# A change to a kernel

A Trainium2 kernel in raw Bass. Each change is traced through the code before it is run; then its result is given, and at the end why.

## The inputs

From the reference program:

~~~python
kernel_name = 'mk_early_fusion_d1_tok_img768_r4_9bf861'
~~~

The reference program's inputs, by name, type and shape:

~~~text
x: float32 [64, 3, 224, 224]
txt: float32 [64, 128, 192]
L0_tok_ln_w: float32 [768]
L0_tok_ln_b: float32 [768]
L0_tok_W: float32 [768, 192]
L0_tok_b: float32 [192]
L0_tok_pos_emd: float32 [1, 196, 192]
L0_attn_A_log: float32 [192, 16]
L0_attn_W_bc: float32 [32, 192]
L0_attn_b_bc: float32 [32]
L0_attn_W_1: float32 [1, 192]
L0_attn_b_1: float32 [1]
L0_attn_W_d: float32 [192, 1]
L0_attn_b_d: float32 [192]
L0_ffn_Wg: float32 [128, 192]
L0_ffn_e_bias: float32 [128]
L0_ffn_W_gate_up: float32 [128, 192, 928]
L0_ffn_W_down: float32 [128, 464, 192]
L0_ffn_Wsg: float32 [192, 928]
L0_ffn_Wsu: float32 [192, 928]
L0_ffn_Wsd: float32 [928, 192]
~~~

## The kernel

This version passes the check below. Parts that the changes do not touch are left out, as marked.

~~~python
from contextlib import ExitStack
import concourse.bass as bass
from concourse import mybir
F32 = mybir.dt.float32
BF16 = mybir.dt.bfloat16
U32 = mybir.dt.uint32
ALU = mybir.AluOpType
ACT = mybir.ActivationFunctionType
AX = mybir.AxisListType
B, L, D, N = 64, 324, 192, 16
IMG, TXT = 196, 128
PATCH, PC = 768, 6
ROWS = (98, 98, 128)
OFF = (0, 98, 196)
PAIRS = B // 2
T_ALL = B * L
LO, HI = 128, D - 128
E, CAP, TOPK = 128, 192, 6
HID, HC = 464, 116
NF = HID // HC
SHID = 928
NJ = SHID // HC
HALF = CAP // 2
SCALE = 2.5
EPS = 1e-5
BIG = 3.0e38
XW = D + 2
class Turn:
    def __init__(self, v, p, h):
        self.v, self.p, self.h = v, p, h
    @classmethod
    def fixed(cls, n):
        return cls(n, n % 2, n // 2)
    def plus(self, k):
        return Turn(self.v + k, (self.p + k) % 2, self.h + (self.p + k) // 2)
def wait(eng, sem, value):
    if not (isinstance(value, int) and value <= 0):
        eng.wait_ge(sem, value)
def schedule(engine):
    at = []
    def put(piece, lag, k, **steps):
        if engine in steps:
            at.append((steps[engine], len(at), (piece, lag, k)))
    for n in range(N):
        b, lag = 2 * (n - 2) + 1, 0
        if b < 0:
            b, lag = b + 32, -1
        put("fill_b", lag, n, pe=b, act=b + 1, pool=b + 2)
        d, lag = (2 * n - 1.5, 0) if n else (30.5, -1)
        put("decay", lag, n, act=d + 0.3)
        put("scan", 0, n, dve=2 * n)
        put("fill_c", 0, n, pe=2 * n, dve=2 * n + 1.2, pool=2 * n + 2)
    for k in range(3):
        put("down_a", 3, k, pe=0.1 + 2 * k)
        put("down", 3, k, pe=1.1 + 2 * k, dve=2.1 + 2 * k)
        put("store_out", 3, k, sp=2.6 + 2 * k)
        put("resid", 1, k, pe=4.9 + 1.8 * k, dve=5.7 + 1.8 * k)
        put("x2_turn", 1, k, pe=15.2 + 1.1 * k, act=16.2 + 1.1 * k)
        put("x1_turn", -1, k, pe=18.2 + 1.1 * k, act=19.2 + 1.1 * k)
        put("step_size", -1, k, pe=25.2 + k, act=26.2 + k)
    put("load_x", -2, 0, sp=1.5)
    put("load_txt", -1, 0, sp=14)
    put("ln2_stats", 1, 0, dve=10.3, act=11.3)
    put("ln2_apply", 1, 0, dve=12.3, act=13)
    put("emb_scale", -1, 0, dve=11.1)
    put("ln1_stats", -1, 0, dve=12.4, act=13.4)
    put("ln1_apply", -1, 0, dve=14.4, act=15.4)
    for k in range(2):
        put("gate", 1, k, pe=22.1 + k, act=23.3 + k)
        put("emb_a", -2, k, pe=8.5 + 6 * k, act=7.5 + 5.2 * k)
# ... lines 71 to 87 left out
SCHEDULE = {engine: schedule(engine) for engine in ("pe", "act", "dve", "pool", "sp")}
WORK, SUMS = 0, 1
BANK = {"resid": WORK, "x2_turn": WORK, "gate": WORK, "count": WORK, "x1_turn": WORK, "bc_values": WORK, "step_size": WORK, "find": WORK,
        "down": SUMS, "emb": SUMS}
FIRST_BODY, LOOP_FROM, LOOP_TO, LAST_BODY = -2, 3, 29, PAIRS + 2
def pieces(engine, i):
    return [x for x in SCHEDULE[engine] if (PAIRS - 1 if x[0] in ("find_a", "find") else 0) <= i - x[1] < PAIRS]
def bank_uses(i):
    return [sum(BANK.get(kind) == bank for kind, _, _ in pieces("pe", i)) for bank in (WORK, SUMS)]
def use_number(i, before):
    def use(piece, k, ago=0):
        bank = BANK[piece]
        same = [(x[0], x[2]) for x in pieces("pe", i - ago) if BANK.get(x[0]) == bank]
        return before[bank] - (len(same) if ago else 0) + same.index((piece, k)) + 1
    return use
def run_bodies(eng, engine, body):
    before = [0, 0]
# ... lines 105 to 107 left out
        before = add(bank_uses(i), 1)
# ... lines 109 to 114 left out
    before = add(steady, LOOP_TO - LOOP_FROM)
    for i in range(LOOP_TO, LAST_BODY + 1):
        body(Turn.fixed(i), pieces(engine, i), use_number(i, before))
        before = add(bank_uses(i), 1)
def build(nc, a, out):
    dram_x = nc.dram_tensor("token_rows", (T_ALL + CAP, XW), F32).ap()
    dram_cnt = nc.dram_tensor("running_counts", (E * B, L), F32).ap()
    with ExitStack() as outer:
        ident = outer.enter_context(nc.sbuf_tensor("ident", [128, 128], F32))
        found = tuple(outer.enter_context(nc.sbuf_tensor(name, [HALF, 2, E], F32)) for name in ("base", "row"))
        with ExitStack() as ctx:
            phase1(nc, ctx, a, out, dram_x, dram_cnt, ident, found)
        with ExitStack() as ctx:
            phase2(nc, ctx, a, out, dram_x, dram_cnt, ident, found)
class Buffers:
    def __init__(self, nc, ctx, ident, found):
        sb = lambda name, shape, dt=F32: ctx.enter_context(nc.sbuf_tensor(name, shape, dt))
# ... lines 132 to 151 left out
        self.ws_d = sb("ws_d", [HC, NJ, D])
        two = lambda name, shape, dt=F32, n=2: [sb(f"{name}{p}", shape, dt) for p in range(n)]
        self.x_in = sb("x_in", [128, 2, PC, IMG])
        self.x_sq = sb("x_sq", [128, PC, IMG])
        self.emb = sb("emb", [ROWS[0], 2, 2, 196])
        self.h = two("h", [128, 2, 3, D])
        self.h2 = two("h2_", [128, 2, 3, D])
        self.xn = sb("xn", [128, 2, 3, LO])
        self.xm = two("xm", [128, 3, 2, HI])
        self.x2 = sb("x2", [128, 2, 3, XW])
        self.moments = two("moments", [128, 6, 6])
        self.mean_var = two("mean_var", [128, 6, 2])
        self.xf = sb("xf", [128, 3, L])
        self.x2f = two("x2f", [128, 3, L])
        self.delta = two("delta", [128, 3, L])
        self.du = two("du", [128, 3, L])
        self.soft = sb("soft", [128, 3, L])
        self.bcv = sb("bcv", [32, 3, L])[:]
        self.mid_part = sb("mid_part", [32, 3, L], BF16)
        self.parts = two("parts", [96, 3, L], BF16)
        self.decay = two("decay", [128, 3, L])
        self.b_wide = two("b_wide", [128, 3, L])
        self.state = two("state", [128, 3, L], n=4)
        self.y = two("y", [128, 3, L])
        self.th = sb("th", [HC, 2, L])
        self.ag = sb("ag", [HC, 2, L])
        self.inter = sb("inter", [HC, NJ, 2, L])
        self.gt = sb("gt", [128, 6, E])
        self.ch = sb("ch", [128, 6, E])
        self.mask = sb("mask", [128, 6, E], BF16)
        self.top8 = sb("top8", [128, 6, 8])
        self.stat = sb("stat", [128, 3, 6, 6])
        self.cnt = sb("cnt", [E, 2 * L])
        self.run = sb("run", [E, 1])
        self.ps = ctx.enter_context(nc.psum_tensor("ps", [128, 8, 512], F32))
def prepare(nc, ctx, a, out, dram_x, b):
    sem = lambda name: ctx.enter_context(nc.semaphore(name))
    counted, filled, made, loaded, prepared = sem("counted"), sem("filled"), sem("made"), sem("loaded"), sem("prepared")
    mean_full, bias_full, a_exp, padded = sem("mean_full"), sem("bias_full"), sem("a_exp"), sem("padded")
    with ExitStack() as tmp:
        sb = lambda name, shape, dt=F32: tmp.enter_context(nc.sbuf_tensor(name, shape, dt))
# ... lines 193 to 199 left out
        zero_tiles = [b.ident[:], b.ident_bf[:], b.pick[:], b.wbc[:], b.wg[:, 1:3], b.ws_g[:, 1:3], b.ws_u[:, 1:3], b.zeros[:],
                      b.gt[:], b.x2[:, :, :, D:XW], b.run[:], b.stat[:], b.block_of[:], *(t[:, :, 0:2, :] for t in (*b.h, *b.h2)),
                      *(t[:, :, 0:1] for t in b.decay)]
        loads = [
            (w_raw, a["w_tok"]), (ln_w, a["ln_w"]), (ln_b, a["ln_b"]), (b_tok, a["b_tok"].broadcast_to([ROWS[0], D])),
# ... lines 205 to 227 left out
        with nc.Block() as block:
            @block.gpsimd
            def _(pool):
                nc.gpsimd.iota(slot_int, [[1, CAP]], base=0, channel_multiplier=0).then_inc(counted, 1)
                nc.gpsimd.iota(lane_int, [[0, 1]], base=0, channel_multiplier=B).then_inc(counted, 1)
                pool.wait_ge(filled, len(zero_tiles))
                for tile in (b.ident, b.ident_bf):
                    nc.gpsimd.affine_select(out=tile[:], in_=tile[:], compare_op=ALU.not_equal, fill=1.0, base=0,
                                            pattern=[[-1, 128]], channel_multiplier=1).then_inc(made, 1)
                for part in range(3):
                    pool.wait_ge(made, 2 + part)
                    rows = b.pick[32 * part:32 * part + 32, :]
                    nc.gpsimd.affine_select(out=rows, in_=rows, compare_op=ALU.not_equal, fill=1.0, base=0,
                                            pattern=[[-1, 32]], channel_multiplier=1).then_inc(made, 1)
                pool.wait_ge(made, 5)
            @block.sync
            def _(sp):
                sp.wait_ge(filled, len(zero_tiles))
                for to, source in loads[0::2]:
                    sp.dma_start(to, source).then_inc(loaded, 16)
                for k in range(2):
                    rows = slice(T_ALL + HALF * k, T_ALL + HALF * k + HALF)
                    sp.dma_start(dram_x[rows], b.zeros[0:HALF, 0:XW]).then_inc(padded, 16)
                    sp.dma_start(out[rows], b.zeros[0:HALF, 0:D]).then_inc(padded, 16)
                sp.wait_ge(padded, 64)
            @block.vector
            def _(dve):
                done = [0]
                def step(ins):
                    done[0] += 1
                    ins.then_inc(prepared, 1)
                    dve.wait_ge(prepared, done[0])
# ... lines 260 to 268 left out
                for c in range(PC):
                    step(nc.vector.tensor_scalar(b.w_tok[:, c, 0:D], w_raw[:, c, :], ln_w[:, c:c + 1], None, ALU.mult))
                for c in range(PC):
                    step(nc.vector.tensor_scalar(b.xf[:].rearrange("p a b -> p (a b)")[:, 128 * c:128 * c + 128],
                                                 b.ones[:], ln_b[:, c:c + 1], None, ALU.mult))
                dve.wait_ge(mean_full, 1)
                step(nc.vector.tensor_tensor(b.w_tok[:, :, 0:D], b.w_tok[:, :, 0:D],
# ... lines 276 to 284 left out
                dve.wait_ge(a_exp, 1)
                step(nc.vector.tensor_scalar(b.a_neg[:], b.a_neg[:], -1.0, None, ALU.mult))
                step(nc.vector.scalar_tensor_tensor(b.bd[:], b.wd[:], b1, b.bd[:], ALU.mult, ALU.add))
                step(nc.vector.tensor_scalar(b.ws_d[:], b.ws_d[:], 0.5, None, ALU.mult))
            @block.scalar
            def _(act):
                act.wait_ge(filled, len(zero_tiles))
                for to, source in loads[1::2]:
                    act.dma_start(to, source).then_inc(loaded, 16)
                act.wait_ge(loaded, 16 * len(loads))
                nc.scalar.activation(b.a_neg[:], b.a_neg[:], ACT.Exp).then_inc(a_exp, 1)
            @block.tensor
            def _(pe):
                pe.wait_ge(prepared, 3 + PC)
                for c in range(PC):
                    mm = nc.tensor.matmul(b.ps[:, 0, 0:D], mean_w, b.w_tok[:, c, 0:D], start=(c == 0), stop=(c == PC - 1))
                mm.then_inc(mean_full, 1)
                pe.wait_ge(prepared, 3 + 2 * PC)
                for c in range(PC):
                    wide = b.xf[:].rearrange("p a b -> p (a b)")[:, 128 * c:128 * c + ROWS[0]]
                    mm = nc.tensor.matmul(b.ps[0:ROWS[0], 1, 0:D], wide, w_raw[:, c, :], start=(c == 0), stop=(c == PC - 1))
                mm.then_inc(bias_full, 1)
def phase1(nc, ctx, a, out, dram_x, dram_cnt, ident, found):
    b = Buffers(nc, ctx, ident, found)
    prepare(nc, ctx, a, out, dram_x, b)
    sem = lambda name: ctx.enter_context(nc.semaphore(name))
    ps, stat = b.ps, b.stat
    flat = ps[:].rearrange("p b c -> p (b c)")
    b_bank, c_bank = 0, 2 * 512
    gu_ps = ps[0:HC, 4:6, 0:L]
    work, sums = ps[:, 6, :], ps[:, 7, :]
    x_loaded, sq_ready, sq_used = sem("x_loaded"), sem("sq_ready"), sem("sq_used")
    txt_loaded = [sem(f"txt_loaded{p}") for p in range(2)]
    work_full, work_free = sem("work_full"), sem("work_free")
    sums_full, sums_free = sem("sums_full"), sem("sums_free")
    emb_var, emb_log, emb_r0, emb_done = sem("emb_var"), sem("emb_log"), sem("emb_r0"), sem("emb_done")
    ln_var = [sem(f"ln{k}_var") for k in (1, 2)]
    ln_log = [sem(f"ln{k}_log") for k in (1, 2)]
    ln_r0 = [sem(f"ln{k}_r0") for k in (1, 2)]
    ln_scale = [sem(f"ln{k}_scale") for k in (1, 2)]
    ln_done = [sem(f"ln{k}_done") for k in (1, 2)]
    parts_ready = sem("parts_ready")
    soft_abs, soft_exp, soft_ready, du_ready = sem("soft_abs"), sem("soft_exp"), sem("soft_ready"), sem("du_ready")
    decay_ready, scan_done = sem("decay_ready"), sem("scan_done")
    b_full, b_copied, input_ready = sem("b_full"), sem("b_copied"), sem("input_ready")
    c_full, c_used, y_added = sem("c_full"), sem("c_used"), sem("y_added")
    resid_done = sem("resid_done")
    mask_ready, factor_ready, cnt_ready = sem("mask_ready"), sem("factor_ready"), sem("cnt_ready")
    block_step, find_ready = sem("block_step"), sem("find_ready")
    g_full, th_ready, g_used = sem("g_full"), sem("th_ready"), sem("g_used")
    u_full, inter_ready, out_ready = sem("u_full"), sem("inter_ready"), sem("out_ready")
    out_stored = [[sem(f"out_stored{p}{k}") for k in range(3)] for p in range(2)]
    rows_stored, cnt_stored = sem("rows_stored"), sem("cnt_stored")
    waited = sem("waited")
    LINKS = {"emb": 7, "ln1": 5, "ln2": 5, "bc": 4, "soft": 1, "choose": 5, "weigh": 4}
    chains = {k: sem(f"chain_{k}") for k in LINKS}
    class Chain:
        def __init__(self, eng, name, t, start=0):
            self.eng, self.sem, self.base, self.n = eng, chains[name], LINKS[name] * t.v, start
        def __call__(self, ins, alone=False):
            self.n += 1
            ins.then_inc(self.sem, 1)
            self.eng.wait_ge(self.sem, self.base + self.n)
            if alone:
                self.eng.sem_inc(waited, 1)
    def token_rows(dram, t, k):
        return dram[bass.ds(t.v * (2 * L), 2 * L)].rearrange("(b r) d -> r b d", b=2)[OFF[k]:OFF[k] + ROWS[k]]
    with nc.Block() as block:
        @block.sync
        def _(sp):
            def body(i, todo, use):
                for kind, lag, k in todo:
                    t = i.plus(-lag)
                    if kind == "load_x":
                        wait(sp, emb_var, t.v)
                        sp.dma_start(b.x_in[:], a["x"][bass.ds(t.v * 2, 2)].rearrange("b p c t -> p b c t")).then_inc(x_loaded, 16)
                    elif kind == "load_txt":
                        wait(sp, resid_done, t.v - 1)
                        sp.dma_start(b.h[t.p][:, :, 2, :], a["txt"][bass.ds(t.v * 2, 2)].rearrange("b r d -> r b d")).then_inc(txt_loaded[t.p], 16)
                    elif kind == "store_out":
                        sp.wait_ge(sums_free, use("down", k))
                        sp.dma_start(token_rows(out, t, k), b.h2[t.p][0:ROWS[k], :, k, :]).then_inc(out_stored[t.p][k], 16)
                    elif kind == "store_mid":
                        sp.wait_ge(factor_ready, t.v + 1)
                        for c in range(3):
                            sp.dma_start(token_rows(dram_x, t, c), b.x2[0:ROWS[c], :, c, :]).then_inc(rows_stored, 16)
                        sp.wait_ge(cnt_ready, t.v + 1)
                        sp.dma_start(dram_cnt.rearrange("(e b) l -> e b l", e=E)[:, bass.ds(t.v * 2, 2), :],
                                     b.cnt[:].rearrange("e (b l) -> e b l", b=2)).then_inc(cnt_stored, 16)
            run_bodies(sp, "sp", body)
            for p in range(2):
                for k in range(3):
                    sp.wait_ge(out_stored[p][k], 16 * PAIRS // 2)
            sp.wait_ge(rows_stored, 48 * PAIRS)
            sp.wait_ge(cnt_stored, 16 * PAIRS)
        @block.gpsimd
        def _(pool):
            def body(i, todo, use):
                for kind, lag, n in todo:
                    t = i.plus(-lag)
                    if kind == "fill_b":
                        if n == 0:
                            pool.wait_ge(du_ready, t.v + 1)
                        pool.wait_ge(b_copied, N * t.v + n + 1)
                        wait(pool, y_added, 15 * t.v + (max(n - 4, 1) if n >= 4 else n - 3))
                        nc.gpsimd.tensor_tensor(b.state[n % 4][:], b.du[t.p][:], b.b_wide[n % 2][:], ALU.mult).then_inc(input_ready, 1)
                    elif kind == "fill_c" and n > 0:
                        pool.wait_ge(c_used, N * t.v + n + 1)
                        y = b.y[t.p][:]
                        if n == 1:
                            wait(pool, resid_done, t.v - 1)
                            nc.gpsimd.tensor_tensor(y, b.state[0][:], b.state[1][:], ALU.add).then_inc(y_added, 1)
                        else:
                            pool.wait_ge(y_added, 15 * t.v + n - 1)
                            nc.gpsimd.tensor_tensor(y, y, b.state[n % 4][:], ALU.add).then_inc(y_added, 1)
            run_bodies(pool, "pool", body)
        @block.scalar
        def _(act):
            def rsqrt_guess(m, rows, cols, var_sem, log_sem, out_sem, t):
                act.wait_ge(var_sem, t.v + 1)
                nc.scalar.activation(stat[0:rows, m, 5, 0:cols], stat[0:rows, m, 4, 0:cols], ACT.Ln).then_inc(log_sem, 1)
                act.wait_ge(log_sem, t.v + 1)
                nc.scalar.activation(stat[0:rows, m, 5, 0:cols], stat[0:rows, m, 5, 0:cols], ACT.Exp, scale=-0.5).then_inc(out_sem, 1)
            def body(i, todo, use):
                for kind, lag, k in todo:
                    t = i.plus(-lag)
                    if kind == "decay":
                        if k == 0:
                            act.wait_ge(du_ready, t.v + 1)
                        wait(act, scan_done, N * t.v + k - 1)
                        to = b.decay[k % 2]
                        nc.scalar.activation(to[:, 0:2, 1:L], b.delta[t.p][:, 0:2, 1:L], ACT.Exp, scale=b.a_neg[:, 0, k:k + 1])
                        nc.scalar.activation(to[:, 2, 1:L], b.delta[t.p][:, 2, 1:L], ACT.Exp, scale=b.a_neg[:, 1, k:k + 1]).then_inc(decay_ready, 1)
                    elif kind == "fill_b":
                        act.wait_ge(b_full, N * t.v + k + 1)
                        wait(act, input_ready, N * t.v + k - 1)
                        nc.scalar.activation(b.b_wide[k % 2][:].rearrange("p a t -> p (a t)"), flat[:, b_bank:b_bank + 3 * L], ACT.Copy).then_inc(b_copied, 1)
                    elif kind == "emb_a":
                        act.wait_ge(x_loaded, 16 * t.v + 16)
                        wait(act, sq_used, 2 * t.v + k)
                        nc.scalar.activation(b.x_sq[:], b.x_in[:, k], ACT.Square).then_inc(sq_ready, 1)
                    elif kind == "emb":
                        act.wait_ge(sums_full, use(kind, k))
                        if k == 0:
                            wait(act, emb_done, t.v)
                        nc.scalar.activation(b.emb[:, k].rearrange("p a b -> p (a b)"), sums[0:ROWS[0], 0:392], ACT.Copy).then_inc(sums_free, 1)
                    elif kind == "emb_stats":
                        rsqrt_guess(0, ROWS[0], 4, emb_var, emb_log, emb_r0, t)
                    elif kind in ("ln1_stats", "ln2_stats"):
                        m = int(kind[2]) - 1
                        rsqrt_guess(m + 1, 128, 6, ln_var[m], ln_log[m], ln_r0[m], t)
                    elif kind in ("ln1_apply", "ln2_apply"):
                        m = int(kind[2]) - 1
                        act.wait_ge(ln_scale[m], t.v + 1)
                        if m == 0:
                            wait(act, du_ready, t.v)
                            source, to, width = b.h[t.p], b.xn, LO
                        else:
                            wait(act, cnt_ready, t.v)
                            wait(act, rows_stored, 48 * t.v)
# ... lines 445 to 452 left out
                    elif kind == "x1_turn":
                        act.wait_ge(work_full, use(kind, k))
                        if k == 0:
                            wait(act, du_ready, t.v)
                        nc.scalar.activation(b.xf[:, k, :], work[:, 0:L], ACT.Copy).then_inc(work_free, 1)
                    elif kind == "x2_turn":
                        act.wait_ge(work_full, use(kind, k))
                        if k == 0:
                            wait(act, u_full, 2 * NJ * (t.v - 1))
                        nc.scalar.activation(b.x2f[t.p][:, k, :], work[:, 0:L], ACT.Copy).then_inc(work_free, 1)
                    elif kind == "bc_values":
                        act.wait_ge(work_full, use(kind, k))
                        wait(act, parts_ready, t.v)
                        nc.scalar.activation(b.bcv[:, 0, :], work[0:32, 0:L], ACT.Identity, bias=b.bc_bias[:, 0:1])
                        nc.scalar.activation(b.bcv[:, 1, :], work[32:64, 0:L], ACT.Identity, bias=b.bc_bias[:, 1:2])
                        nc.scalar.activation(b.bcv[:, 2, :], work[64:96, 0:L], ACT.Copy).then_inc(work_free, 1)
                    elif kind == "step_size":
                        col = 1 if k == 2 else 0
                        act.wait_ge(work_full, use(kind, k))
                        if k == 0:
                            wait(act, du_ready, t.v)
                            wait(act, decay_ready, N * (t.v - 1))
                        scale, bias = b.wd[:, col:col + 1], b.bd[:, col:col + 1]
# ... lines 476 to 486 left out
                        nc.scalar.activation(b.gt[0:98, 3 * k:3 * k + 2, :], work[0:98, 0:256].rearrange("p (k e) -> p k e", k=2), ACT.Tanh, scale=0.5)
                        nc.scalar.activation(b.gt[:, 3 * k + 2, :], work[:, 256:384], ACT.Tanh, scale=0.5).then_inc(work_free, 1)
                    elif kind == "up_g":
                        act.wait_ge(g_full, 2 * NJ * t.v + k + 1)
                        wait(act, g_used, 2 * NJ * t.v + k - 1)
                        nc.scalar.activation(b.th[:, k % 2], gu_ps[:, k % 2], ACT.Tanh, scale=0.5).then_inc(th_ready, 1)
            run_bodies(act, "act", body)
        @block.vector
        def _(dve):
            def newton(m, rows, cols, link):
                s = stat[0:rows, m, :, 0:cols]
                link(nc.vector.tensor_tensor(s[:, 0, :], s[:, 5, :], s[:, 5, :], ALU.mult))
                link(nc.vector.scalar_tensor_tensor(s[:, 1, :], s[:, 0, :], -0.5, s[:, 4, :], ALU.mult, ALU.mult))
                link(nc.vector.scalar_tensor_tensor(s[:, 3, :], s[:, 1, :], 1.5, s[:, 5, :], ALU.add, ALU.mult))
                return s[:, 3, :]
            def body(i, todo, use):
                for kind, lag, k in todo:
                    t = i.plus(-lag)
                    if kind == "scan":
                        dve.wait_ge(decay_ready, N * t.v + k + 1)
                        dve.wait_ge(input_ready, N * t.v + k + 1)
                        s = b.state[k % 4][:].rearrange("p a t -> p (a t)")
                        nc.vector.tensor_tensor_scan(s, b.decay[k % 2][:].rearrange("p a t -> p (a t)"), s, 0.0,
                                                     ALU.mult, ALU.add).then_inc(scan_done, 1)
                    elif kind == "fill_c":
                        dve.wait_ge(c_full, N * t.v + k + 1)
                        dve.wait_ge(scan_done, N * t.v + k + 1)
                        s = b.state[k % 4][:].rearrange("p a t -> p (a t)")
                        nc.vector.tensor_tensor(s, s, flat[:, c_bank:c_bank + 3 * L], ALU.mult).then_inc(c_used, 1)
                    elif kind == "down":
                        dve.wait_ge(sums_full, use(kind, k))
                        r, to = ROWS[k], b.h2[t.p]
                        ins = nc.vector.tensor_tensor(to[0:r, :, k, :], to[0:r, :, k, :], sums[0:r, 0:2 * D].rearrange("p (b d) -> p b d", b=2), ALU.add)
                        ins.then_inc(sums_free, 1)
                        if k == 2:
                            dve.wait_ge(sums_free, use(kind, k))
                            nc.vector.memset(stat[0:1, 0, 2, 4:5], 0.0).then_inc(out_ready, 1)
                    elif kind == "resid":
                        dve.wait_ge(work_full, use(kind, k))
                        wait(dve, out_stored[t.p][k], 16 * t.h)
                        r = ROWS[k]
                        nc.vector.tensor_tensor(b.h2[t.p][0:r, :, k, 0:LO], b.h[t.p][0:r, :, k, 0:LO],
                                                work[0:r, 0:2 * LO].rearrange("p (b d) -> p b d", b=2), ALU.add)
                        nc.vector.tensor_tensor(b.h2[t.p][0:r, :, k, LO:D], b.h[t.p][0:r, :, k, LO:D],
                                                work[0:r, 2 * LO:2 * LO + 2 * HI].rearrange("p (b d) -> p b d", b=2), ALU.add).then_inc(work_free, 1)
                        if k == 2:
                            dve.wait_ge(work_free, use(kind, k))
                            nc.vector.memset(stat[0:1, 0, 2, 5:6], 0.0).then_inc(resid_done, 1)
                    elif kind == "emb_stats":
# ... lines 536 to 538 left out
                        s = stat[0:ROWS[0], 0, :, 0:4]
                        link(nc.vector.tensor_scalar(s[:, 0, :], col(D), 1.0 / PATCH, None, ALU.mult))
                        link(nc.vector.tensor_tensor(s[:, 1, :], s[:, 0, :], s[:, 0, :], ALU.mult))
                        link(nc.vector.scalar_tensor_tensor(s[:, 2, :], col(D + 2), 1.0 / PATCH, s[:, 1, :], ALU.mult, ALU.subtract))
                        nc.vector.tensor_scalar(s[:, 4, :], s[:, 2, :], 0.0, EPS, ALU.max, ALU.add).then_inc(emb_var, 1)
                    elif kind == "emb_scale":
                        dve.wait_ge(emb_r0, t.v + 1)
# ... lines 546 to 548 left out
                        to = b.h[t.p][0:ROWS[0], :, 0:2, :]
                        link(nc.vector.tensor_tensor(to, b.emb[:, :, :, 0:D], r, ALU.mult))
                        nc.vector.tensor_tensor(to, to, b.pos[:].unsqueeze(1).broadcast_to([ROWS[0], 2, 2, D]), ALU.add).then_inc(emb_done, 1)
                    elif kind in ("ln1_stats", "ln2_stats"):
                        m = int(kind[2]) - 1
                        if m == 0:
                            dve.wait_ge(emb_done, t.v + 1)
                            dve.wait_ge(txt_loaded[t.p], 16 * t.h + 16)
                            source = b.h[t.p]
                        else:
                            dve.wait_ge(resid_done, t.v + 1)
                            source = b.h2[t.p]
# ... lines 561 to 569 left out
                    elif kind in ("ln1_apply", "ln2_apply"):
# ... lines 571 to 573 left out
                        r = newton(m + 1, 128, 6, link)
                        nc.vector.scalar_tensor_tensor(stat[:, m + 1, 2, :], b.mean_var[m][:, :, 0], -1.0, r, ALU.mult, ALU.mult).then_inc(ln_scale[m], 1)
                    elif kind == "bc_values":
                        dve.wait_ge(work_free, use(kind, k))
                        wait(dve, c_full, N * (t.v - 1))
                        p, v = b.parts[t.p], b.bcv
                        link = Chain(dve, "bc", t)
# ... lines 581 to 586 left out
                    elif kind == "softplus":
                        dve.wait_ge(soft_ready, t.v + 1)
                        dve.wait_ge(work_free, use("step_size", 2))
                        wait(dve, input_ready, N * (t.v - 1))
                        link = Chain(dve, "soft", t)
                        link(nc.vector.tensor_tensor(b.delta[t.p][:], b.delta[t.p][:], b.soft[:], ALU.add))
                        nc.vector.tensor_tensor(b.du[t.p][:], b.delta[t.p][:], b.xf[:], ALU.mult).then_inc(du_ready, 1)
                    elif kind == "choose":
                        link = Chain(dve, "choose", t, (0, 2, 4)[k])
# ... lines 596 to 610 left out
                    elif kind == "weigh":
                        link = Chain(dve, "weigh", t, (0, 1)[k])
                        den = b.top8[:, :, 0]
                        if k == 0:
                            dve.wait_ge(mask_ready, t.v + 1)
                            link(nc.vector.tensor_tensor(b.ch[:], b.gt[:], b.mask[:], ALU.mult))
                        else:
                            link(nc.vector.tensor_reduce(den, b.ch[:], AX.X, ALU.add))
                            link(nc.vector.tensor_scalar(den, den, 1e-20, None, ALU.add))
                            link(nc.vector.reciprocal(b.top8[:, :, 1], den))
                            nc.vector.tensor_scalar(b.x2[:, :, :, D], b.top8[:, :, 1].rearrange("p (b k) -> p b k", b=2), SCALE / 4, None, ALU.mult).then_inc(factor_ready, 1)
                    elif kind == "count":
                        dve.wait_ge(work_full, use(kind, k))
# ... lines 624 to 638 left out
                    elif kind == "find":
                        dve.wait_ge(work_full, use(kind, k))
                        nc.vector.tensor_scalar(b.base[:], work[0:HALF, 0:2 * E].rearrange("p (q e) -> p q e", q=2), float(L), None, ALU.mult)
                        nc.vector.tensor_copy(b.row[:], work[0:HALF, 2 * E:4 * E].rearrange("p (q e) -> p q e", q=2)).then_inc(work_free, 1)
                    elif kind == "up_g":
                        dve.wait_ge(th_ready, 2 * NJ * t.v + k + 1)
                        wait(dve, inter_ready, 2 * NJ * t.v + k - 1)
                        nc.vector.scalar_tensor_tensor(b.ag[:, k % 2], b.th[:, k % 2], 1.0, gu_ps[:, k % 2], ALU.add, ALU.mult).then_inc(g_used, 1)
                    elif kind == "up_u":
                        dve.wait_ge(u_full, 2 * NJ * t.v + k + 1)
                        dve.wait_ge(g_used, 2 * NJ * t.v + k + 1)
                        if k == 0:
                            wait(dve, out_ready, t.v)
                        nc.vector.tensor_tensor(b.inter[:, k // 2, k % 2], b.ag[:, k % 2], gu_ps[:, k % 2], ALU.mult).then_inc(inter_ready, 1)
            run_bodies(dve, "dve", body)
        @block.tensor
        def _(pe):
            def up(weights, t, k):
                q, to, cols = k % 2, gu_ps[:, k % 2, :], slice(HC * (k // 2), HC * (k // 2) + HC)
                nc.tensor.matmul(to, weights[:, 0, cols], b.x2f[t.p][:, q, :], start=True, stop=False)
                return nc.tensor.matmul(to, weights[:, 1 + q, cols], b.x2f[t.p][:, 2, :], start=False, stop=True)
            def spread(t, n, c, bank):
                rhs, edge = b.parts[t.p][:, c, :], 512 - L
                row = lambda q: b.pick[:, 16 * q + n:16 * q + n + 1].broadcast_to([96, 128])
                to = lambda first, last: flat[:, bank + first:bank + last]
                nc.tensor.matmul(to(0, L), row(0), rhs, start=True, stop=True)
                nc.tensor.matmul(to(L, 512), row(1), rhs[:, 0:edge], start=True, stop=True)
                nc.tensor.matmul(to(512, 2 * L), row(1), rhs[:, edge:L], start=True, stop=True)
                return nc.tensor.matmul(to(2 * L, 3 * L), b.pick2[:, n, :], rhs, start=True, stop=True)
            def body(i, todo, use):
                for kind, lag, k in todo:
                    t = i.plus(-lag)
                    if BANK.get(kind) == WORK:
                        wait(pe, work_free, use(kind, k) - 1)
                    elif kind in ("down_a", "emb_a"):
                        wait(pe, sums_free, use(kind[:-2], k) - 1)
                    if kind == "fill_b":
                        if k == 0:
                            pe.wait_ge(parts_ready, t.v + 1)
                        wait(pe, b_copied, N * t.v + k)
                        spread(t, k, 0, b_bank).then_inc(b_full, 1)
                    elif kind == "fill_c":
                        wait(pe, c_used, N * t.v + k)
                        spread(t, k, 1, c_bank).then_inc(c_full, 1)
                    elif kind in ("down_a", "down"):
                        pe.wait_ge(inter_ready, 2 * NJ * (t.v + 1))
                        q = 0 if kind == "down_a" else 1
                        for j in range(NJ):
                            mm = nc.tensor.matmul(sums[0:ROWS[k], D * q:D * q + D], b.inter[:, j, q, OFF[k]:OFF[k] + ROWS[k]], b.ws_d[:, j, :],
                                                  start=(j == 0), stop=(j == NJ - 1))
                        if q == 1:
                            mm.then_inc(sums_full, 1)
                    elif kind == "resid":
                        pe.wait_ge(y_added, 15 * (t.v + 1))
                        for q in range(3):
                            mm = nc.tensor.transpose(work[0:ROWS[k], 128 * q:128 * q + 128], b.y[t.p][:, q, OFF[k]:OFF[k] + ROWS[k]], b.ident[:])
                        mm.then_inc(work_full, 1)
                    elif kind in ("x1_turn", "x2_turn"):
                        m = int(kind[1]) - 1
                        pe.wait_ge(ln_done[m], t.v + 1)
                        x = (b.xn, b.x2)[m]
                        for c in range(3):
                            r = ROWS[c]
                            source = x[0:r, k, c, 0:LO] if k < 2 else b.xm[m][0:r, c].rearrange("p b d -> p (b d)")
                            mm = nc.tensor.transpose(work[:, OFF[c]:OFF[c] + r], source, b.ident[0:r, 0:r])
                        mm.then_inc(work_full, 1)
# ... lines 705 to 724 left out
                    elif kind in ("emb_a", "emb"):
                        pe.wait_ge(sq_ready, 2 * t.v + k + 1)
                        c = 0 if kind == "emb_a" else 1
                        at = slice(98 * c, 98 * c + 98)
                        for f in range(PC):
# ... lines 730 to 753 left out
EXPERT_ORDER = [
# ... lines 755 to 757 left out
E_FIRST, E_FROM, E_TO, E_LAST = -3, 3, 125, E
def run_experts(eng, body):
    def todo(i):
        return [x for x in EXPERT_ORDER if 0 <= i - x[1] < E]
    for i in range(E_FIRST, E_FROM):
        body(Turn.fixed(i), todo(i))
    with eng.Fori(0, (E_TO - E_FROM) // 2) as r:
        for q in range(2):
            start = Turn.fixed(E_FROM + q)
            body(Turn(start.v + 2 * r, start.p, start.h + r), EXPERT_ORDER)
    for i in range(E_TO, E_LAST + 1):
        body(Turn.fixed(i), todo(i))
def phase2(nc, ctx, a, out, dram_x, dram_cnt, ident, found):
    sb = lambda name, shape, dt=F32: ctx.enter_context(nc.sbuf_tensor(name, shape, dt))
    sem = lambda name: ctx.enter_context(nc.semaphore(name))
    KC = D // 2
# ... lines 774 to 776 left out
    two = lambda name, shape, dt=F32: [sb(f"{name}{p}", shape, dt) for p in range(2)]
# ... lines 778 to 791 left out
    ps = ctx.enter_context(nc.psum_tensor("e_ps", [128, 8, 512], F32))
    g_ps, u_ps = ps[0:HC, 0:2, 0:2 * CAP], ps[0:HC, 2:4, 0:2 * CAP]
    slots_counted = sem("slots_counted")
    with nc.Block() as block:
        @block.gpsimd
        def _(pool):
            nc.gpsimd.iota(slot_int[:], [[HALF, 2]], base=0, channel_multiplier=1).then_inc(slots_counted, 1)
        @block.vector
        def _(dve):
            dve.wait_ge(slots_counted, 1)
            nc.vector.tensor_copy(tk[:, 0, :], slot_int[:])
# ... lines 803 to 812 left out
    with nc.Block() as block:
        @block.sync
        def _(sp):
            def body(i, todo):
                for kind, lag in todo:
                    t = i.plus(-lag)
                    if kind == "load_up":
                        wait(sp, e_u_full, t.v - 1)
                        sp.dma_start(w_up[t.p][:], a["we_up"][bass.ds(t.v, 1)].rearrange("o p c f -> p (o c) f")).then_inc(up_loaded[t.p], 16)
                    elif kind == "load_down":
                        wait(sp, down_full, t.v - 1)
                        sp.dma_start(w_down[t.p][:], a["we_down"][bass.ds(t.v, 1)].rearrange("o p c f -> p (o c) f")).then_inc(down_loaded[t.p], 16)
            run_experts(sp, body)
        @block.gpsimd
        def _(pool):
            def body(i, todo):
                for kind, lag in todo:
                    t = i.plus(-lag)
                    if kind == "row":
                        pool.wait_ge(row_ready, t.v + 1)
                        wait(pool, passed_ready, t.v - 1)
                        pool.sem_inc(waited, 1)
                        for q in range(2):
                            nc.gpsimd.indirect_dma_start(counts[t.p][:, q, :], None, dram_cnt, bass.IndirectOffsetOnAxis(ap=row_idx[t.p][:, q:q + 1], axis=0)).then_inc(counts_loaded[t.p], 16)
                    elif kind == "token":
                        pool.wait_ge(token_ready, t.v + 1)
                        wait(pool, weight_ready, t.v - 1)
                        pool.sem_inc(waited, 1)
                        for q in range(2):
                            nc.gpsimd.indirect_dma_start(xg[t.p][:, q, :], None, dram_x, bass.IndirectOffsetOnAxis(ap=gather_idx[t.p][:, q:q + 1], axis=0)).then_inc(x_gathered[t.p], 16)
                    elif kind == "scatter":
                        pool.wait_ge(scatter_ready, t.v + 1)
                        pool.wait_ge(yo_ready, t.v + 1)
                        before = t.plus(-1)
                        wait(pool, added[before.p], 32 * before.h + 32)
                        pool.sem_inc(waited, 1)
                        for q in range(2):
                            nc.gpsimd.indirect_dma_start(out, bass.IndirectOffsetOnAxis(ap=scatter_idx[t.p][:, q:q + 1], axis=0), yo[t.p][:, q, :], None, compute_op=ALU.add).then_inc(added[t.p], 16)
            run_experts(pool, body)
            for p in range(2):
                pool.wait_ge(added[p], 32 * E // 2)
        @block.scalar
        def _(act):
            def body(i, todo):
                for kind, lag in todo:
                    t = i.plus(-lag)
                    if kind == "turn":
                        act.wait_ge(turn_full, t.v + 1)
                        wait(act, e_u_full, t.v - 1)
                        nc.scalar.activation(xgt[t.p][:].rearrange("p c s -> p (c s)"), ps[0:KC, 5, 0:2 * CAP], ACT.Copy).then_inc(xgt_ready, 1)
                    elif kind == "gate":
                        act.wait_ge(gate_full, t.v + 1)
                        wait(act, weight_ready, t.v)
                        nc.scalar.activation(tw[:], ps[0:HALF, 6, 0:2], ACT.Tanh, scale=0.5).then_inc(tw_ready, 1)
                    elif kind == "up_g":
                        act.wait_ge(e_g_full, t.v + 1)
                        wait(act, e_g_used, t.v)
                        nc.scalar.activation(th[:], g_ps, ACT.Tanh, scale=0.5).then_inc(e_th_ready, 1)
            run_experts(act, body)
        @block.vector
        def _(dve):
            def body(i, todo):
                for kind, lag in todo:
                    t = i.plus(-lag)
                    if kind == "row":
                        wait(dve, counts_loaded[t.p], 32 * t.h)
                        nc.vector.tensor_copy(row_idx[t.p][:], row[:, :, bass.ds(t.v, 1)].rearrange("p q o -> p (q o)")).then_inc(row_ready, 1)
                    elif kind == "token":
                        dve.wait_ge(counts_loaded[t.p], 32 * t.h + 32)
                        slots = tk[:, 0, :].unsqueeze(2).broadcast_to([HALF, 2, L])
                        nc.vector.tensor_tensor(passed[:], counts[t.p][:], slots, ALU.is_le).then_inc(passed_ready, 1)
                        dve.wait_ge(passed_ready, t.v + 1)
                        nc.vector.tensor_reduce(tk[:, 1, :], passed[:], AX.X, ALU.add).then_inc(sum_ready, 1)
                        dve.wait_ge(sum_ready, t.v + 1)
                        nc.vector.tensor_tensor(tk[:, 1, :], tk[:, 1, :], base[:, :, bass.ds(t.v, 1)].rearrange("p q o -> p (q o)"), ALU.add).then_inc(token_steps, 1)
                        dve.wait_ge(token_steps, 2 * t.v + 1)
                        nc.vector.scalar_tensor_tensor(tk[:, 2, :], tk[:, 1, :], float(T_ALL), tk[:, 0, :], ALU.is_ge, ALU.mult).then_inc(token_steps, 1)
                        dve.wait_ge(token_steps, 2 * t.v + 2)
                        wait(dve, x_gathered[t.p], 32 * t.h)
                        nc.vector.tensor_tensor(tokens[:, :, bass.ds(t.v, 1)].rearrange("p q o -> p (q o)"), tk[:, 1, :], tk[:, 2, :], ALU.add)
                        nc.vector.tensor_tensor(gather_idx[t.p][:], tk[:, 1, :], tk[:, 2, :], ALU.add).then_inc(token_ready, 1)
                    elif kind == "up_g":
                        dve.wait_ge(e_th_ready, t.v + 1)
                        wait(dve, e_inter_ready, t.v)
                        nc.vector.scalar_tensor_tensor(ag[:], th[:], 1.0, g_ps, ALU.add, ALU.mult).then_inc(e_g_used, 1)
                    elif kind == "down":
                        dve.wait_ge(down_full, t.v + 1)
                        dve.wait_ge(weight_ready, t.v + 1)
                        wait(dve, added[t.p], 32 * t.h)
                        nc.vector.tensor_tensor(yo[t.p][:], ps[0:HALF, 4, 0:2 * D].rearrange("p (q d) -> p q d", q=2),
                                                weight[t.p][:].unsqueeze(2).broadcast_to([HALF, 2, D]), ALU.mult).then_inc(yo_ready, 1)
                        nc.vector.tensor_copy(scatter_idx[t.p][:], tokens[:, :, bass.ds(t.v, 1)].rearrange("p q o -> p (q o)")).then_inc(scatter_ready, 1)
                    elif kind == "up_u":
                        dve.wait_ge(e_u_full, t.v + 1)
                        dve.wait_ge(e_g_used, t.v + 1)
                        wait(dve, down_full, t.v)
                        nc.vector.tensor_tensor(inter[:], ag[:], u_ps, ALU.mult).then_inc(e_inter_ready, 1)
                    elif kind == "gate":
                        dve.wait_ge(tw_ready, t.v + 1)
                        dve.wait_ge(x_gathered[t.p], 32 * t.h + 32)
                        wait(dve, yo_ready, t.v - 1)
                        nc.vector.scalar_tensor_tensor(weight[t.p][:], tw[:], 1.0, xg[t.p][:, :, D], ALU.add, ALU.mult).then_inc(weight_ready, 1)
            run_experts(dve, body)
        @block.tensor
        def _(pe):
            def apply(to_bank, t, first):
                for f in range(NF):
                    for c in range(2):
                        mm = nc.tensor.matmul(ps[0:HC, to_bank + f // 2, CAP * (f % 2):CAP * (f % 2) + CAP],
                                              w_up[t.p][:, c, first + HC * f:first + HC * f + HC], xgt[t.p][:, c, :], start=(c == 0), stop=(c == 1))
                return mm
            def body(i, todo):
                for kind, lag in todo:
                    t = i.plus(-lag)
                    if kind == "turn":
                        pe.wait_ge(x_gathered[t.p], 32 * t.h + 32)
                        wait(pe, xgt_ready, t.v)
                        for c in range(2):
                            for q in range(2):
                                mm = nc.tensor.transpose(ps[0:KC, 5, CAP * c + HALF * q:CAP * c + HALF * q + HALF], xg[t.p][:, q, KC * c:KC * c + KC], ident[0:HALF, 0:HALF])
                        mm.then_inc(turn_full, 1)
                    elif kind == "gate":
                        pe.wait_ge(xgt_ready, t.v + 1)
                        pe.wait_ge(up_loaded[t.p], 16 * t.h + 16)
                        wait(pe, tw_ready, t.v)
                        for q in range(2):
                            for c in range(2):
                                mm = nc.tensor.matmul(ps[0:HALF, 6, q:q + 1], xgt[t.p][:, c, HALF * q:HALF * q + HALF], w_up[t.p][:, c, 2 * HID:2 * HID + 1], start=(c == 0), stop=(c == 1))
                        mm.then_inc(gate_full, 1)
                    elif kind == "up_g":
                        wait(pe, e_g_used, t.v)
                        apply(0, t, 0).then_inc(e_g_full, 1)
                    elif kind == "up_u":
                        wait(pe, e_inter_ready, t.v)
                        apply(2, t, HID).then_inc(e_u_full, 1)
                    elif kind == "down":
                        pe.wait_ge(e_inter_ready, t.v + 1)
                        pe.wait_ge(down_loaded[t.p], 16 * t.h + 16)
                        wait(pe, yo_ready, t.v)
                        for q in range(2):
                            for f in range(NF):
                                at = CAP * (f % 2) + HALF * q
                                mm = nc.tensor.matmul(ps[0:HALF, 4, D * q:D * q + D], inter[:, f // 2, at:at + HALF], w_down[t.p][:, f, :], start=(f == 0), stop=(f == NF - 1))
                        mm.then_inc(down_full, 1)
# ... lines 957 to 985 left out
def kernel(**inputs):
# ... lines 987 to 991 left out
    for name, value in _layout(inputs).items():
        arrays[f"in_{name}"] = np.ascontiguousarray(value)
        args[name] = nc.dram_tensor(f"in_{name}", value.shape, mybir.dt.from_np(value.dtype), kind="ExternalInput").ap()
    out = nc.dram_tensor("out_rows", (T_ALL + CAP, D), F32, kind="ExternalOutput").ap()
# ... lines 996 to 999 left out
~~~

## The check

Each version is built for the chip and then run in the instruction-level simulator with its race detector on. The run must end, and the outputs must be finite and agree with the reference within bounds. A version can fail by a data race, a semaphore race, a deadlock, NaN or inf, wrong values, a read of memory that it has not written, or a refusal by the build. The simulator fills memory that was never written with NaN and refuses most reads of bytes that still belong to an earlier tile.

## Change 1, to the kernel above

~~~diff
--- before.py
+++ after.py
@@ -42,14 +42,13 @@
         if engine in steps:
             at.append((steps[engine], len(at), (piece, lag, k)))
     for n in range(N):
-        b, lag = 2 * (n - 2) + 1, 0
-        if b < 0:
-            b, lag = b + 32, -1
-        put("fill_b", lag, n, pe=b, act=b + 1, pool=b + 2)
+        b, lag = (2 * n - 1.1, 0) if n else (30.9, -1)
+        put("fill_b", lag, n, pe=b, dve=b + 0.9)
         d, lag = (2 * n - 1.5, 0) if n else (30.5, -1)
         put("decay", lag, n, act=d + 0.3)
         put("scan", 0, n, dve=2 * n)
-        put("fill_c", 0, n, pe=2 * n, dve=2 * n + 1.2, pool=2 * n + 2)
+        put("fill_c", 0, n, pe=2 * n - 0.4, act=2 * n + 0.5, pool=2 * n + 1.8)
+        put("add_y", 0, n, pool=2 * n + 2.7)
     for k in range(3):
         put("down_a", 3, k, pe=0.1 + 2 * k)
         put("down", 3, k, pe=1.1 + 2 * k, dve=2.1 + 2 * k)
@@ -170,7 +169,7 @@
         self.mid_part = sb("mid_part", [32, 3, L], BF16)
         self.parts = two("parts", [96, 3, L], BF16)
         self.decay = two("decay", [128, 3, L])
-        self.b_wide = two("b_wide", [128, 3, L])
+        self.c_wide = two("c_wide", [128, 3, L])
         self.state = two("state", [128, 3, L], n=4)
         self.y = two("y", [128, 3, L])
         self.th = sb("th", [HC, 2, L])
@@ -326,8 +325,8 @@
     parts_ready = sem("parts_ready")
     soft_abs, soft_exp, soft_ready, du_ready = sem("soft_abs"), sem("soft_exp"), sem("soft_ready"), sem("du_ready")
     decay_ready, scan_done = sem("decay_ready"), sem("scan_done")
-    b_full, b_copied, input_ready = sem("b_full"), sem("b_copied"), sem("input_ready")
-    c_full, c_used, y_added = sem("c_full"), sem("c_used"), sem("y_added")
+    b_full, input_ready = sem("b_full"), sem("input_ready")
+    c_full, c_copied, c_used, y_added = sem("c_full"), sem("c_copied"), sem("c_used"), sem("y_added")
     resid_done = sem("resid_done")
     mask_ready, factor_ready, cnt_ready = sem("mask_ready"), sem("factor_ready"), sem("cnt_ready")
     block_step, find_ready = sem("block_step"), sem("find_ready")
@@ -382,13 +381,11 @@
             def body(i, todo, use):
                 for kind, lag, n in todo:
                     t = i.plus(-lag)
-                    if kind == "fill_b":
-                        if n == 0:
-                            pool.wait_ge(du_ready, t.v + 1)
-                        pool.wait_ge(b_copied, N * t.v + n + 1)
-                        wait(pool, y_added, 15 * t.v + (max(n - 4, 1) if n >= 4 else n - 3))
-                        nc.gpsimd.tensor_tensor(b.state[n % 4][:], b.du[t.p][:], b.b_wide[n % 2][:], ALU.mult).then_inc(input_ready, 1)
-                    elif kind == "fill_c" and n > 0:
+                    if kind == "fill_c":
+                        pool.wait_ge(c_copied, N * t.v + n + 1)
+                        pool.wait_ge(scan_done, N * t.v + n + 1)
+                        nc.gpsimd.tensor_tensor(b.state[n % 4][:], b.state[n % 4][:], b.c_wide[n % 2][:], ALU.mult).then_inc(c_used, 1)
+                    elif kind == "add_y" and n > 0:
                         pool.wait_ge(c_used, N * t.v + n + 1)
                         y = b.y[t.p][:]
                         if n == 1:
@@ -415,10 +412,10 @@
                         to = b.decay[k % 2]
                         nc.scalar.activation(to[:, 0:2, 1:L], b.delta[t.p][:, 0:2, 1:L], ACT.Exp, scale=b.a_neg[:, 0, k:k + 1])
                         nc.scalar.activation(to[:, 2, 1:L], b.delta[t.p][:, 2, 1:L], ACT.Exp, scale=b.a_neg[:, 1, k:k + 1]).then_inc(decay_ready, 1)
-                    elif kind == "fill_b":
-                        act.wait_ge(b_full, N * t.v + k + 1)
-                        wait(act, input_ready, N * t.v + k - 1)
-                        nc.scalar.activation(b.b_wide[k % 2][:].rearrange("p a t -> p (a t)"), flat[:, b_bank:b_bank + 3 * L], ACT.Copy).then_inc(b_copied, 1)
+                    elif kind == "fill_c":
+                        act.wait_ge(c_full, N * t.v + k + 1)
+                        wait(act, c_used, N * t.v + k - 1)
+                        nc.scalar.activation(b.c_wide[k % 2][:].rearrange("p a t -> p (a t)"), flat[:, c_bank:c_bank + 3 * L], ACT.Copy).then_inc(c_copied, 1)
                     elif kind == "emb_a":
                         act.wait_ge(x_loaded, 16 * t.v + 16)
                         wait(act, sq_used, 2 * t.v + k)
@@ -502,17 +499,17 @@
             def body(i, todo, use):
                 for kind, lag, k in todo:
                     t = i.plus(-lag)
-                    if kind == "scan":
+                    if kind == "fill_b":
+                        dve.wait_ge(b_full, N * t.v + k + 1)
+                        into = flat[:, b_bank:b_bank + 3 * L]
+                        nc.vector.tensor_tensor(into, into, b.du[t.p][:].rearrange("p a t -> p (a t)"), ALU.mult).then_inc(input_ready, 1)
+                    elif kind == "scan":
                         dve.wait_ge(decay_ready, N * t.v + k + 1)
                         dve.wait_ge(input_ready, N * t.v + k + 1)
+                        wait(dve, y_added, 15 * t.v + (max(k - 4, 1) if k >= 4 else k - 3))
                         s = b.state[k % 4][:].rearrange("p a t -> p (a t)")
-                        nc.vector.tensor_tensor_scan(s, b.decay[k % 2][:].rearrange("p a t -> p (a t)"), s, 0.0,
+                        nc.vector.tensor_tensor_scan(s, b.decay[k % 2][:].rearrange("p a t -> p (a t)"), flat[:, b_bank:b_bank + 3 * L], 0.0,
                                                      ALU.mult, ALU.add).then_inc(scan_done, 1)
-                    elif kind == "fill_c":
-                        dve.wait_ge(c_full, N * t.v + k + 1)
-                        dve.wait_ge(scan_done, N * t.v + k + 1)
-                        s = b.state[k % 4][:].rearrange("p a t -> p (a t)")
-                        nc.vector.tensor_tensor(s, s, flat[:, c_bank:c_bank + 3 * L], ALU.mult).then_inc(c_used, 1)
                     elif kind == "down":
                         dve.wait_ge(sums_full, use(kind, k))
                         r, to = ROWS[k], b.h2[t.p]
@@ -675,10 +672,10 @@
                     if kind == "fill_b":
                         if k == 0:
                             pe.wait_ge(parts_ready, t.v + 1)
-                        wait(pe, b_copied, N * t.v + k)
+                        wait(pe, scan_done, N * t.v + k)
                         spread(t, k, 0, b_bank).then_inc(b_full, 1)
                     elif kind == "fill_c":
-                        wait(pe, c_used, N * t.v + k)
+                        wait(pe, c_copied, N * t.v + k)
                         spread(t, k, 1, c_bank).then_inc(c_full, 1)
                     elif kind in ("down_a", "down"):
                         pe.wait_ge(inter_ready, 2 * NJ * (t.v + 1))
~~~

### Trace

1. The hunks in order.
- `schedule`: `fill_b` goes to pe 2n-1.1 and dve 2n-0.2 (n=0: 30.9 and 31.8, lag -1). `fill_c` goes to pe 2n-0.4, act 2n+0.5, pool 2n+1.8. `add_y` is new on pool at 2n+2.7.
- `Buffers`: `b_wide` becomes `c_wide`, same shape.
- Semaphores: `b_copied` leaves, `c_copied` comes.
- Pool: the product with du leaves together with its waits on `du_ready`, `b_copied` and `y_added`. The product with C and the sum into y are now separate pieces.
- Act: copies C (banks 2-3) into `c_wide` instead of B.
- DVE: multiplies B in place in banks 0-1 by `du`; the scan reads PSUM and writes `state`; the old `fill_c` leaves.
- PE: `fill_b` waits on `scan_done`, `fill_c` on `c_copied`.

2. Are the operands legal? The new DVE product has one PSUM input (`into`) and one SBUF input (`b.du`), with fp32 output to PSUM. The scan takes `decay` from SBUF and its second input from PSUM. The Trainium skill allows VectorE at most one PSUM tensor input and asks for 4-byte writes there; both hold. Pool now touches only `state`, `c_wide` and `y`, all SBUF. Shapes are [128, 972] on both sides of each flat operand. `c_wide` replaces `b_wide` byte for byte, so no space question arises.

3. Can PE overwrite banks 0-1 early? `wait(pe, scan_done, N * t.v + k)`: for t=0, k=1 the value is 1, scan 0 done. For t=5, k=0 it is 80, which is scan 15 of turn 4. DVE's product waits `b_full` N*t+k+1 and the scan waits `input_ready` N*t+k+1, so write, product, scan and next write form a chain. No bank conflict there.

4. The C path. Act waits `c_full` 16t+k+1; PE's next spread waits `c_copied` 16t+k, so banks 2-3 are not rewritten during the copy. `c_wide[k%2]` is reused after `c_used` 16t+k-1, which counts product k-2. At k=0 of turn t that is product 14 of turn t-1, the same parity. Pool waits `c_copied` and `scan_done`, both 16t+n+1, before multiplying in place.

5. Can a scan overwrite a state still in use? Add n brings `y_added` to 15t+n. Scan 4 waits 15t+1, the first add, which read states 0 and 1. Scan 5 also waits 15t+1. Scan 8 waits 15t+4 for state 0. Scan 15 waits 15t+11 for state 3. Scan 0 of the next turn waits 15t-3, add 12 of the turn before; scan 3 waits 15t, add 15. Every reader is covered by `wait(dve, y_added, ...)`. The adds wait `c_used` 16t+n+1, so they see finished products.

6. Is there a cycle? By schedule position: PE B at 2n-1.1 needs the scan at 2n-2; DVE product 2n-0.2; scan 2n; PE C at 2n-0.4 needs the act copy at 2n-1.5; act 2n+0.5 needs pool 2n-2.2; pool 2n+1.8 needs the scan at 2n; the scan needs add n-4 at 2n-5.3. Across bodies, add 15 at 32.7 closes body i, while scan 3 sits at 6 in body i+1. Every dependence listed here points forward in position, so these chains do not deadlock.

7. Buffers whose guards moved. `softplus` waits `input_ready` N*(t-1), which counts all products of turn t-2, the last users of the same `du` half. `parts` is rewritten after `c_full` N*(t-1); PE issues `fill_b` 15 at 28.9 before `fill_c` 15 at 29.6, so that count still covers both. `y` keeps `resid_done`.

8. Who orders the first read of `du`? The removed lines were `if n == 0: pool.wait_ge(du_ready, t.v + 1)`. The writer is DVE in `softplus`: `nc.vector.tensor_tensor(b.du[t.p][:], ...).then_inc(du_ready, 1)`. The new reader, also DVE, waits only `dve.wait_ge(b_full, N * t.v + k + 1)`. Sharing the engine is not enough: the Trainium skill's Vector page says the DRAIN does not make a same-engine read-after-write safe and that a semaphore is needed. This code elsewhere waits on its own semaphores, `Chain` among them.

9. Does `b_full` imply the du write indirectly? In a middle turn, PE's `fill_b` 0 first waits `scan_done` 16t, which is scan 15 at DVE position 30. If `softplus` stands earlier than that, scan 15's completion comes after du's, and the gap closes. The exact position of `softplus` is among the left-out lines of `schedule`.

10. The first trip differs. Turn 0's `fill_b` 0 has lag -1, so it runs in body -1. Pieces of lag 0 need i>=0, so body -1 has no scan and no `fill_b` 1..15. The PE wait is `scan_done` 0, which `wait` skips. What remains is `parts_ready` 1, raised by `bc_values`. The only printed wait on `du_ready` 1 is act's decay 0, and its `decay_ready` is first awaited by scan 0, after the product. The `softplus` link covers the delta sum, not du itself.

11. Could another DVE piece of body -1 stand between? Lag 1 and 3 pieces are absent there. `emb_scale`, `ln1_stats` and `ln1_apply` stand at 11.1 to 14.4, before `step_size` (act to 28.2), which `softplus` needs. `emb_stats` and `bc_values` have unseen positions. `bc_values` had to serve PE's B spread at 29 in the passing schedule, which suggests it precedes `softplus`. Unless one of those two follows `softplus`, the product reads `du` with no wait on its write.

12. Forecast: the PSUM and state rotations close, and no cycle appears. The likeliest first failure is an unordered DVE write and read of `du` for turn 0 in body -1, a data race. It would be absent only if an unseen schedule line puts a waited-on DVE piece between the two.

Verdict before the run: it fails with a data race (chance of passing: 36 in 100).

### Result

The version failed with a data race.

~~~text
RaceCondition: Single-core race (core 0)
READ(du0) without proper synchronization with prior op WRITE(du0) which is DVE instruction #84, but this READ is only synchronized with DVE instructions through #83.
Prior Instruction I-3599 : DVE TensorTensor wait:S[chain_soft]>=1 out=[dt.float32@du0_set:[[972, 128], [1, 972]]] in=[dt.float32@delta0_set:[[972, 128], [1, 972]], dt.float32@xf_set:[[972, 128], [1, 972]]] op=AluOpType.mult  update:S[du_ready]++1
Current Instruction I-3601 : DVE TensorTensor wait:S[b_full]>=1 out=[dt.float32@ps_set:[[4096, 128], [1, 972]]] in=[dt.float32@ps_set:[[4096, 128], [1, 972]], dt.float32@du0_set:[[972, 128], [1, 972]]] op=AluOpType.mult  update:S[input_ready]++1
~~~

## Trying a fix

Steps 8 to 11 found this. I-3599 is `softplus` writing `du0` and raising `du_ready`; I-3601 is `fill_b` 0 reading it after `b_full` 1, synchronized only through #83, not #84. The repair must restore the dropped `du_ready` wait at that first reader, now on DVE.

~~~diff
--- before.py
+++ after.py
@@ -501,4 +501,6 @@
                     t = i.plus(-lag)
                     if kind == "fill_b":
+                        if k == 0:
+                            dve.wait_ge(du_ready, t.v + 1)
                         dve.wait_ge(b_full, N * t.v + k + 1)
                         into = flat[:, b_bank:b_bank + 3 * L]
~~~

Product 0 of each turn now starts after that turn's `du` write has completed, and products 1 to 15 follow the wait on the same engine. The message places the write, #84, before the read in DVE order, so the wait cannot deadlock on itself. The remaining risk is a second race in left-out lines that relied on the old Pool or Activation waits; the printed rotations of `state`, `c_wide` and the banks close. Chance of passing: 87 in 100.

The patched version passed the check.

The run confirms that the `du_ready` wait at `fill_b` 0 ends the reported race and that the whole version then passes; the patched version was not run on a chip. The patch cures the fault and gives up no part of the change. It waits in all 32 turns, while the message shows the race for turn 0; whether the later turns needed it was not tested.

## Why change 1 failed

The rule that decides the case is on the Trainium skill's VectorE page: program order on DVE does not by itself make a read after a write safe. The reader needs a semaphore wait that covers the completion of the write, and the wait on `du_ready` is the direct one.

Before the change the reader was on Pool, and its `if n == 0: pool.wait_ge(du_ready, t.v + 1)` protected it in each turn.

On a chip, the page measured the tail of a tile read stale when the next DVE op follows with no semaphore, so stale `du` values there are a real hazard; this pair was not run on one.

The trace in hindsight. Step 8 decided it, and step 10 fixed the place: turn 0, body -1, `du` of half 0. Steps 9 and 11 rested on left-out schedule lines for the positions of `softplus`, `bc_values` and `emb_stats`; the result settles that no waited-on DVE piece closed the gap. Step 9's middle-turn cover by `scan_done` 16t was not run separately. The patched version keeps the PSUM, `state` and `c_wide` rotations of steps 3 to 6. One sentence of step 10 is too wide: act's decay 0 is the only printed wait on `du_ready` 1 in body -1, but in body 0 act's `ln1_apply`, `x1_turn` and `step_size` of turn 1 also wait for that value. Those waits come after the product of body -1, so the forecast stands.

To carry over. When a product moves onto the engine that also writes one of its inputs, check that the producer's semaphore wait moves with it: on DVE, queue order alone does not cover a read after a write, and the first trip may skip the waits that cover later ones.
